# A change to a kernel

A Trainium2 kernel in raw Bass. Each change is traced through the code before it is run; then its result is given, and at the end why.

## The inputs

From the reference program:

~~~python
kernel_name = 'mk_adj_resnorm_d1_adj_r2_9a4e15'
_drawn_inputs = setup_inputs
def setup_inputs(seed: int=0):
    np.random.seed(seed)
    _w = jnp.asarray
    def _rec_inputs():
        import jax
        import jax.numpy as jnp
        _gk = jax.random.key(seed)
        x = 7.22e-05 + 1 * jax.random.normal(jax.random.fold_in(_gk, 1), (128, 128, 512), jnp.float32)
        _a = jax.random.bernoulli(jax.random.fold_in(_gk, 2), 0.03125, (128, 128, 128))
        _a = jnp.logical_or(_a, jnp.eye(128, dtype=bool))
        adj = _a.astype(jnp.int32)
        return (x, adj)
    x, adj = _rec_inputs()
    def _L0_gnn_setup():
        import jax, jax.numpy as jnp
        import numpy as np
        import math
        D_MODEL = 512
        N_HEADS = 16
        D_HEAD = D_MODEL // N_HEADS
        B, S = (4, 1024)
        key = jax.random.key(seed)
        ks = jax.random.split(key, 10)
        x = jax.random.normal(ks[0], (B, S, D_MODEL), dtype=jnp.float32)
        mask = jax.random.randint(ks[1], (B, S, S), 0, 2, dtype=jnp.int32)
        eye = jnp.eye(S, dtype=jnp.int32)[None]
        mask = jnp.maximum(mask, eye)
        std = 1.0 / math.sqrt(D_MODEL)
        Wq = jax.random.normal(ks[2], (D_MODEL, D_MODEL), dtype=jnp.float32) * std
        Wk = jax.random.normal(ks[3], (D_MODEL, D_MODEL), dtype=jnp.float32) * std
        Wv = jax.random.normal(ks[4], (D_MODEL, D_MODEL), dtype=jnp.float32) * std
        Wo = jax.random.normal(ks[5], (D_MODEL, D_MODEL), dtype=jnp.float32) * std
        bq = jnp.zeros((D_MODEL,), dtype=jnp.float32)
        bk = jnp.zeros((D_MODEL,), dtype=jnp.float32)
        bv = jnp.zeros((D_MODEL,), dtype=jnp.float32)
        bo = jnp.zeros((D_MODEL,), dtype=jnp.float32)
        return {'x': x, 'mask': mask, 'Wq': Wq, 'bq': bq, 'Wk': Wk, 'bk': bk, 'Wv': Wv, 'bv': bv, 'Wo': Wo, 'bo': bo}
    _L0_gnn_all = _L0_gnn_setup()
    _L0_gnn_in = {k: v for k, v in _L0_gnn_all.items() if k in ('Wq', 'bq', 'Wk', 'bk', 'Wv', 'bv', 'Wo', 'bo')}
    del _L0_gnn_all
    return {'x': x, 'adj': adj, 'L0_gnn_Wq': _L0_gnn_in['Wq'], 'L0_gnn_bq': _L0_gnn_in['bq'], 'L0_gnn_Wk': _L0_gnn_in['Wk'], 'L0_gnn_bk': _L0_gnn_in['bk'], 'L0_gnn_Wv': _L0_gnn_in['Wv'], 'L0_gnn_bv': _L0_gnn_in['bv'], 'L0_gnn_Wo': _L0_gnn_in['Wo'], 'L0_gnn_bo': _L0_gnn_in['bo']}
def setup_inputs(seed=0):
    import zlib
    import numpy as np
    out = dict(_drawn_inputs(seed))
    spreads = {'L0_gnn_bq': (0.0, 0.1),
     'L0_gnn_bk': (0.0, 0.1),
     'L0_gnn_bv': (0.0, 0.1),
     'L0_gnn_bo': (0.0, 0.1)}
    factors = {}
    for name, (base, spread) in spreads.items():
        noise = np.random.default_rng([zlib.crc32(name.encode()), seed]).standard_normal(out[name].shape)
        drawn = base * np.exp(spread * noise) if base else spread * noise
        out[name] = jnp.asarray(drawn.astype(out[name].dtype))
    for name, factor in factors.items():
        out[name] = (out[name] * factor).astype(out[name].dtype)
    return out
~~~

## The kernel

This version passes the check below.

~~~python
from contextlib import ExitStack
import concourse.bass as bass
from concourse import mybir
ALU = mybir.AluOpType
ACT = mybir.ActivationFunctionType
F32 = mybir.dt.float32
F32R = mybir.dt.float32r
I32 = mybir.dt.int32
AX_X = mybir.AxisListType.X
P = 128
GB = 4
ROUND = 8
DH = 32
MASKED = -3.0e38
EPS = 1e-5
def gnn_attention(nc, x, adj, Wq, bq, Wk, bk, Wv, bv, Wo, bo, out):
    NB, S, D = x.shape
    KC = D // P
    H = D // DH
    HC = H // KC
    TOK = GB * S
    SCALE = float(DH) ** -0.5
    assert S == P and KC == GB == HC == 4 and NB % ROUND == 0
    FIRST, LAST = -ROUND, NB + 1
    BODY = 3
    ROUNDS = (NB - ROUND - BODY) // ROUND
    TAIL = BODY + ROUND * ROUNDS
    with ExitStack() as ctx:
        def sb(name, shape, dt=F32):
            return ctx.enter_context(nc.sbuf_tensor(name, shape, dt))
        def bank(name, shape):
            return ctx.enter_context(nc.psum_tensor(name, shape, F32))
        def sem(name):
            return ctx.enter_context(nc.semaphore(name))
        w_hi = [sb(f"w{w}_hi", [P, KC, D], F32R) for w in "kqvo"]
        w_lo = [sb(f"w{w}_lo", [P, KC, D], F32R) for w in "kqvo"]
        x_in = sb("x_in", [P, 2, TOK])
        xT_raw = sb("xT_raw", [P, TOK])
        xT_hi = [sb(f"xT_hi{i}", [P, KC, TOK], F32R) for i in range(2)]
        xT_lo = [sb(f"xT_lo{i}", [P, KC, TOK], F32R) for i in range(2)]
        qT = [sb(f"qT{i}", [P, KC, TOK]) for i in range(2)]
        q_hi = sb("q_hi", [P, KC, S], F32R)
        q_lo = sb("q_lo", [P, KC, S], F32R)
        k_blocks_hi = sb("k_blocks_hi", [P, KC, HC * S], F32R)
        k_blocks_lo = sb("k_blocks_lo", [P, KC, HC * S], F32R)
        kT = [sb(f"kT{i}", [P, KC, TOK]) for i in range(2)]
        v = sb("v", [P, ROUND, D])
        probs = [sb(f"probs{i}", [P, H, S]) for i in range(2)]
        probsT = sb("probsT", [P, 2 * HC, S])
        oT_hi = sb("oT_hi", [P, KC, S], F32R)
        oT_lo = sb("oT_lo", [P, KC, S], F32R)
        rows = sb("rows", [P, 2, D])
        adj_in = sb("adj_in", [P, 4, S], I32)
        mask_add = sb("mask_add", [P, 2, S])
        ident = sb("ident", [P, P])
        bq_col = sb("bq_col", [P, KC])
        bq_scaled = sb("bq_scaled", [P, KC])
        bk_col = sb("bk_col", [P, KC])
        bv_all = sb("bv_all", [P, D])
        bo_all = sb("bo_all", [P, D])
        neg_max = sb("neg_max", [P, 2, H])
        exp_sum = sb("exp_sum", [P, 2, H])
        inv_sum = sb("inv_sum", [P, 2, H])
        moments = sb("moments", [P, 2, 6])
        mean_var = sb("mean_var", [P, 2, 2])
        var_eps = sb("var_eps", [P, 2])
        rstd = sb("rstd", [P, 2])
        minus_half = sb("minus_half", [P, 1])
        eps = sb("eps", [P, 1])
        scores = bank("scores", [P, KC, HC * S])
        pT_bank = [bank(f"pT_bank{i}", [P, HC * S]) for i in range(2)]
        bank_a = bank("bank_a", [P, D])
        bank_b = bank("bank_b", [P, D])
        w_loaded = [None] + [sem(f"w{w}_loaded") for w in "qvo"]
        wk_loaded = [sem(f"wk_loaded{i}") for i in range(KC)]
        bqk_loaded, bv_loaded, bo_loaded = sem("bqk_loaded"), sem("bv_loaded"), sem("bo_loaded")
        x_loaded = [sem(f"x_loaded{i}") for i in range(2)]
        x_first_loaded = [sem(f"x_first_loaded{i}") for i in range(2)]
        adj_loaded = [sem(f"adj_loaded{i}") for i in range(4)]
        rows_loaded = [sem(f"rows_loaded{i}") for i in range(2)]
        rows_stored = [sem(f"rows_stored{i}") for i in range(2)]
        cleared = sem("cleared")
        ident_ready = sem("ident_ready")
        wk_hi_ready, wk_lo_ready = sem("wk_hi_ready"), sem("wk_lo_ready")
        w_hi_ready, w_lo_ready = sem("w_hi_ready"), sem("w_lo_ready")
        bq_ready = sem("bq_ready")
        xT_done, xT_hi_ready, xT_lo_ready = sem("xT_done"), sem("xT_hi_ready"), sem("xT_lo_ready")
        q_done, q_ready = sem("q_done"), sem("q_ready")
        k_done, k_ready = sem("k_done"), sem("k_ready")
        v_done, v_ready = sem("v_done"), sem("v_ready")
        q_hi_ready, q_lo_ready, mask_ready = sem("q_hi_ready"), sem("q_lo_ready"), sem("mask_ready")
        o_hi_ready, o_lo_ready = sem("o_hi_ready"), sem("o_lo_ready")
        y_done, y_added, bo_added = sem("y_done"), sem("y_added"), sem("bo_added")
        moments_ready, mean_ready = sem("moments_ready"), sem("mean_ready")
        var_ready, rstd_ready, normed = sem("var_ready"), sem("rstd_ready"), sem("normed")
        k_hi_ready, k_lo_ready = sem("k_hi_ready"), sem("k_lo_ready")
        scores_done, masked = sem("scores_done"), sem("masked")
        max_ready, exp_ready = sem("max_ready"), sem("exp_ready")
        inv_ready, probs_ready = sem("inv_ready"), sem("probs_ready")
        pT_done, pT_ready, o_done = sem("pT_done"), sem("pT_ready"), sem("o_done")
        class Step:
            def __init__(self, n, u):
                self.n, self.u = n, u
                self.peeled = isinstance(n, int)
            def has(self, ahead):
                return not self.peeled or 0 <= ROUND * self.n + self.u + ahead < NB
            def slot(self, ahead, slots):
                return (self.u + ahead) % slots
            def group(self, ahead):
                return (self.u + ahead) // GB % 2
            def tokens(self, ahead):
                return slice((self.u + ahead) % GB * P, ((self.u + ahead) % GB + 1) * P)
            def fills(self, ahead, slots):
                return (ROUND // slots) * self.n + (self.u + ahead) // slots + 1
            def batch(self, ahead):
                return ROUND * self.n + (self.u + ahead)
        def wait(eng, semaphore, step, ahead, per=1, more=0):
            if step.peeled:
                upto = per * step.batch(ahead) + (more if per > 1 else 1)
                upto = min(upto, per * NB)
                if upto > 0:
                    eng.wait_ge(semaphore, upto)
            else:
                eng.wait_ge(semaphore, per * ROUND * step.n + (per * (step.u + ahead) + (more if per > 1 else 1)))
        def run(eng, do_step):
            for s in range(FIRST, BODY):
                do_step(Step(s // ROUND, s % ROUND))
            with eng.Fori(0, ROUNDS) as n:
                for u in range(BODY, BODY + ROUND):
                    do_step(Step(n, u))
            for s in range(TAIL, LAST + 1):
                do_step(Step(s // ROUND, s % ROUND))
        block = ctx.enter_context(nc.Block())
        @block.sync
        def _(sp):
            staging = [probs[0][:], probs[1][:], v[:, :GB, :], v[:, GB:, :]]
            def load_x(batch, c, dst, loaded):
                blocks = x[bass.ds(batch, GB)].rearrange("b (k t) (c q f) -> c q t (b k) f", t=DH, q=HC, f=DH)
                for q in range(HC):
                    sp.dma_start(dst[DH * q:DH * (q + 1), :].rearrange("t (b f) -> t b f", f=DH),
                                 blocks[c, q]).then_inc(loaded, 16)
            def load_weight(w, dram):
                flat = staging[w].rearrange("p a b -> p (a b)").rearrange("p (c n) -> p c n", c=KC)
                sp.dma_start(flat, dram.rearrange("(c p) n -> p c n", p=P)).then_inc(w_loaded[w], 16)
            for c in range(KC):
                load_x(0, c, x_in[:, c, :] if c < 2 else rows[:, c - 2, :],
                       x_loaded[c] if c < 2 else x_first_loaded[c - 2])
                sp.dma_start(staging[0].rearrange("p a b -> p (a b)")[:, c * D:(c + 1) * D],
                             Wk[c * P:(c + 1) * P, :]).then_inc(wk_loaded[c], 16)
            sp.dma_start(bk_col[:], bk.rearrange("(c p) -> p c", p=P),
                         allow_slow_non_contiguous=True).then_inc(bqk_loaded, 16)
            sp.dma_start(bq_col[:], bq.rearrange("(c p) -> p c", p=P),
                         allow_slow_non_contiguous=True).then_inc(bqk_loaded, 16)
            load_weight(1, Wq)
            def step(st):
                u = st.u
                if st.has(-1):
                    slot = st.slot(-1, 2)
                    if st.peeled and st.batch(-1) < 2:
                        wait(sp, xT_done, st, 3)
                    else:
                        sp.wait_ge(rows_stored[slot], 16 * (st.fills(-1, 2) - 1))
                    sp.dma_start(rows[:, slot, :],
                                 x[bass.ds(st.batch(-1), 1)].rearrange("b t d -> t (b d)")
                                 ).then_inc(rows_loaded[slot], 16)
                c = (u + 2) % KC
                if st.has(10 - c) and not (st.peeled and st.batch(0) < FIRST + 2):
                    wait(sp, xT_done, st, 8)
                    load_x(st.batch(10 - c), c, x_in[:, c % 2, :], x_loaded[c % 2])
                if st.peeled and st.batch(0) == FIRST + 2:
                    load_weight(2, Wv)
                    sp.dma_start(bv_all[:], bv.partition_broadcast(P)).then_inc(bv_loaded, 16)
                if st.peeled and st.batch(0) == FIRST + 3:
                    load_weight(3, Wo)
                    sp.dma_start(bo_all[:], bo.partition_broadcast(P)).then_inc(bo_loaded, 16)
                if st.has(4):
                    slot = st.slot(4, 4)
                    wait(sp, mask_ready, st, 0)
                    sp.dma_start(adj_in[:, slot, :], adj[bass.ds(st.batch(4), 1)].rearrange("b q k -> q (b k)")
                                 ).then_inc(adj_loaded[slot], 16)
                if st.has(-2):
                    slot = st.slot(-2, 2)
                    wait(sp, normed, st, -2)
                    sp.dma_start(out[bass.ds(st.batch(-2), 1)].rearrange("b t d -> t (b d)"),
                                 rows[:, slot, :]).then_inc(rows_stored[slot], 16)
            run(sp, step)
            for slot in range(2):
                sp.wait_ge(rows_stored[slot], 16 * (NB // 2))
        @block.gpsimd
        def _(pool):
            nc.gpsimd.memset(ident[:], 0.0).then_inc(cleared, 1)
            nc.gpsimd.memset(minus_half[:], -0.5).then_inc(cleared, 1)
            nc.gpsimd.memset(eps[:], EPS).then_inc(cleared, 1)
            pool.wait_ge(cleared, 3)
            nc.gpsimd.affine_select(out=ident[:], in_=ident[:], compare_op=ALU.not_equal, fill=1.0, base=0,
                                    pattern=[[-1, P]], channel_multiplier=1).then_inc(ident_ready, 1)
            nc.gpsimd.memset(k_blocks_hi[:].bitcast(F32), 0.0).then_inc(cleared, 1)
            nc.gpsimd.memset(k_blocks_lo[:].bitcast(F32), 0.0).then_inc(cleared, 1)
            pool.wait_ge(cleared, 5)
            def k_low(st, j):
                rows_j, keys_j = slice(DH * j, DH * (j + 1)), slice(j * S, (j + 1) * S)
                wait(pool, k_lo_ready, st, 1, per=4, more=j)
                wait(pool, k_hi_ready, st, 1, per=4, more=j + 1)
                nc.gpsimd.tensor_tensor(k_blocks_lo[rows_j, :, keys_j], kT[st.group(1)][rows_j, :, st.tokens(1)],
                                        k_blocks_hi[rows_j, :, keys_j].bitcast(F32),
                                        ALU.subtract).then_inc(k_lo_ready, 1)
            def step(st):
                wait(pool, k_lo_ready, st, 0, per=4, more=4)
                if st.has(1):
                    pool.wait_ge(adj_loaded[st.slot(1, 4)], 16 * st.fills(1, 4))
                    wait(pool, masked, st, -1, per=4, more=4)
                if st.has(-2):
                    slot = st.slot(-2, 2)
                    if st.peeled and st.batch(-2) == 0:
                        pool.wait_ge(bo_loaded, 16)
                    pool.wait_ge(rows_loaded[slot], 16 * st.fills(-2, 2))
                    nc.gpsimd.tensor_tensor(rows[:, slot, :], rows[:, slot, :], bo_all[:],
                                            ALU.add).then_inc(bo_added, 1)
                if st.has(1):
                    nc.gpsimd.tensor_scalar(mask_add[:, st.slot(1, 2), :],
                                            adj_in[:, st.slot(1, 4), :],
                                            0.0, MASKED, ALU.is_equal, ALU.mult).then_inc(mask_ready, 1)
                if st.has(1):
                    wait(pool, mask_ready, st, 1)
                    wait(pool, bo_added, st, -2)
                    k_low(st, 0)
                    k_low(st, 1)
                if st.has(-2):
                    two = st.slot(-2, 2)
                    wait(pool, k_lo_ready, st, 1, per=4, more=2)
                    wait(pool, mean_ready, st, -2)
                    nc.gpsimd.tensor_tensor(var_eps[:, two:two + 1], mean_var[:, two, 1:2], eps[:],
                                            ALU.add).then_inc(var_ready, 1)
                    wait(pool, var_ready, st, -2)
                    nc.gpsimd.tensor_tensor(rstd[:, two:two + 1], var_eps[:, two:two + 1], minus_half[:],
                                            ALU.pow).then_inc(rstd_ready, 1)
                if st.has(1):
                    wait(pool, rstd_ready, st, -2)
                    k_low(st, 2)
                    k_low(st, 3)
            run(pool, step)
        @block.scalar
        def _(act):
            staging = [probs[0][:], probs[1][:], v[:, :GB, :], v[:, GB:, :]]
            def wk_hi(c):
                act.wait_ge(wk_loaded[c], 16)
                nc.scalar.activation(w_hi[0][:, c, :], staging[0].rearrange("p a b -> p (a b)")[:, c * D:(c + 1) * D],
                                     ACT.Copy).then_inc(wk_hi_ready, 1)
            def weight_hi(w):
                act.wait_ge(w_loaded[w], 16)
                nc.scalar.activation(w_hi[w][:].rearrange("p c n -> p (c n)"),
                                     staging[w].rearrange("p a b -> p (a b)"),
                                     ACT.Copy).then_inc(w_hi_ready, 1)
            def exps(st, ahead, c):
                two = st.slot(ahead, 2)
                wait(act, max_ready, st, ahead, per=4, more=c + 1)
                for h in range(HC * c, HC * (c + 1)):
                    last = nc.scalar.activation(probs[two][:, h, :], probs[two][:, h, :], ACT.Exp,
                                                bias=neg_max[:, two, h:h + 1],
                                                accum_out=exp_sum[:, two, h:h + 1])
                last.then_inc(exp_ready, 1)
            def k_high(st, heads):
                for j in heads:
                    rows_j = slice(DH * j, DH * (j + 1))
                    nc.scalar.activation(k_blocks_hi[rows_j, :, j * S:(j + 1) * S],
                                         kT[st.group(1)][rows_j, :, st.tokens(1)],
                                         ACT.Copy).then_inc(k_hi_ready, 1)
            def probsT_out(st, c):
                wait(act, pT_done, st, -1, per=4, more=c + 1)
                if c >= 2:
                    wait(act, o_done, st, -1, per=4, more=c - 1)
                nc.scalar.activation(probsT[:, c % 2 * HC:(c % 2 + 1) * HC, :].rearrange("p h q -> p (h q)"),
                                     pT_bank[c % 2][:], ACT.Copy).then_inc(pT_ready, 1)
            def step(st):
                chunk = st.u % GB
                if st.has(-2):
                    wait(act, o_done, st, -2, per=4, more=4)
                    nc.scalar.activation(oT_hi[:].rearrange("p c q -> p (c q)"), bank_a[:],
                                         ACT.Copy).then_inc(o_hi_ready, 1)
                if st.has(-1):
                    if not st.has(3):
                        exps(st, -1, 2)
                    exps(st, -1, 3)
                if st.has(8):
                    if chunk == 0:
                        wait(act, v_done, st, 3)
                    wait(act, xT_done, st, 8)
                    nc.scalar.activation(xT_hi[st.group(8)][:, chunk, :], xT_raw[:],
                                         ACT.Copy).then_inc(xT_hi_ready, 1)
                if st.peeled and st.batch(0) < -GB:
                    wk_hi(chunk)
                if st.peeled and st.batch(0) == -GB - 1:
                    weight_hi(1)
                if st.peeled and st.batch(0) == -GB:
                    act.wait_ge(bqk_loaded, 32)
                    act.wait_ge(bq_ready, 1)
                if st.has(-1) and not st.has(4):
                    for c in range(KC):
                        probsT_out(st, c)
                if st.has(0):
                    exps(st, 0, 0)
                if st.has(4):
                    wait(act, k_done, st, 4)
                    nc.scalar.activation(kT[st.group(4)][:, chunk, :], bank_a[:], ACT.Identity,
                                         bias=bk_col[:, chunk:chunk + 1]).then_inc(k_ready, 1)
                if st.peeled and st.batch(0) == -GB:
                    weight_hi(2)
                if st.peeled and st.batch(0) == -GB + 1:
                    weight_hi(3)
                if st.has(1):
                    if st.peeled and st.batch(0) == -1:
                        act.wait_ge(cleared, 5)
                    wait(act, k_ready, st, 4)
                    wait(act, scores_done, st, 0, per=4, more=4)
                    k_high(st, (0, 1))
                if st.has(0):
                    exps(st, 0, 1)
                if st.has(1):
                    k_high(st, (2, 3))
                if st.has(-1) and st.has(4):
                    probsT_out(st, 0)
                    probsT_out(st, 1)
                if st.has(4):
                    wait(act, q_done, st, 4)
                    nc.scalar.activation(qT[st.group(4)][:, chunk, :], bank_b[:], ACT.Identity,
                                         bias=bq_scaled[:, chunk:chunk + 1], scale=SCALE).then_inc(q_ready, 1)
                if st.has(1):
                    wait(act, q_ready, st, 4)
                    nc.scalar.activation(q_hi[:], qT[st.group(1)][:, :, st.tokens(1)],
                                         ACT.Copy).then_inc(q_hi_ready, 1)
                if st.has(-1) and st.has(4):
                    probsT_out(st, 2)
                    probsT_out(st, 3)
                if st.has(0) and st.has(4):
                    exps(st, 0, 2)
            run(act, step)
        @block.vector
        def _(dve):
            staging = [probs[0][:], probs[1][:], v[:, :GB, :], v[:, GB:, :]]
            def wk_lo(c):
                dve.wait_ge(wk_hi_ready, c + 1)
                nc.vector.tensor_tensor(w_lo[0][:, c, :], staging[0].rearrange("p a b -> p (a b)")[:, c * D:(c + 1) * D],
                                        w_hi[0][:, c, :].bitcast(F32), ALU.subtract).then_inc(wk_lo_ready, 1)
            def weight_lo(w):
                dve.wait_ge(w_hi_ready, w)
                nc.vector.tensor_tensor(w_lo[w][:].rearrange("p c n -> p (c n)"),
                                        staging[w].rearrange("p a b -> p (a b)"),
                                        w_hi[w][:].bitcast(F32).rearrange("p c n -> p (c n)"),
                                        ALU.subtract).then_inc(w_lo_ready, 1)
            def masked_scores(st, c):
                two = st.slot(0, 2)
                wait(dve, scores_done, st, 0, per=4, more=c + 1)
                nc.vector.tensor_tensor(probs[two][:, HC * c:HC * (c + 1), :],
                                        scores[:, c, :].rearrange("p (j k) -> p j k", j=HC),
                                        mask_add[:, two, :].unsqueeze(1).broadcast_to([P, HC, S]),
                                        ALU.add).then_inc(masked, 1)
            def maxima(st, c):
                two = st.slot(0, 2)
                wait(dve, masked, st, 0, per=4, more=c + 1)
                nc.vector.tensor_reduce(neg_max[:, two, HC * c:HC * (c + 1)],
                                        probs[two][:, HC * c:HC * (c + 1), :], axis=AX_X, op=ALU.max,
                                        negate=True).then_inc(max_ready, 1)
            def normalise(st, ahead, c):
                two = st.slot(ahead, 2)
                heads = slice(HC * c, HC * (c + 1))
                wait(dve, exp_ready, st, ahead, per=4, more=c + 1)
                nc.vector.reciprocal(inv_sum[:, two, heads], exp_sum[:, two, heads]).then_inc(inv_ready, 1)
                wait(dve, inv_ready, st, ahead, per=4, more=c + 1)
                nc.vector.tensor_tensor(probs[two][:, heads, :], probs[two][:, heads, :],
                                        inv_sum[:, two, heads].unsqueeze(2).broadcast_to([P, HC, S]),
                                        ALU.mult).then_inc(probs_ready, 1)
            def step(st):
                chunk, two = st.u % GB, st.slot(0, 2)
                slot = half = st.slot(-2, 2)
                if st.has(-2):
                    wait(dve, o_hi_ready, st, -2)
                    nc.vector.tensor_tensor(oT_lo[:].rearrange("p c q -> p (c q)"), bank_a[:],
                                            oT_hi[:].bitcast(F32).rearrange("p c q -> p (c q)"),
                                            ALU.subtract).then_inc(o_lo_ready, 1)
                if st.has(8):
                    src = x_in[:, chunk % 2, :]
                    if st.peeled and st.batch(8) in (2, 3):
                        src = rows[:, chunk - 2, :]
                        dve.wait_ge(x_first_loaded[chunk - 2], 16 * HC)
                    elif st.peeled and st.batch(8) < 2:
                        dve.wait_ge(x_loaded[chunk], 16 * HC)
                    else:
                        dve.wait_ge(x_loaded[chunk % 2], 16 * HC * (st.fills(8, 2) - 1))
                    wait(dve, xT_lo_ready, st, 7)
                    nc.vector.transpose(xT_raw[:], src).then_inc(xT_done, 1)
                if st.has(0):
                    wait(dve, mask_ready, st, 0)
                    masked_scores(st, 0)
                    masked_scores(st, 1)
                    maxima(st, 0)
                    maxima(st, 1)
                    masked_scores(st, 2)
                    masked_scores(st, 3)
                if st.has(-1):
                    normalise(st, -1, 2)
                    normalise(st, -1, 3)
                if st.has(0):
                    maxima(st, 2)
                if st.has(-2):
                    wait(dve, y_done, st, -2)
                    wait(dve, bo_added, st, -2)
                    nc.vector.tensor_tensor(rows[:, slot, :], bank_b[:], rows[:, slot, :],
                                            ALU.add).then_inc(y_added, 1)
                    wait(dve, y_added, st, -2)
                    nc.vector.bn_stats(moments[:, half, :], rows[:, slot, :]).then_inc(moments_ready, 1)
                if st.has(-2):
                    wait(dve, moments_ready, st, -2)
                if st.has(0):
                    maxima(st, 3)
                if st.has(-2):
                    nc.vector.bn_aggr(mean_var[:, half, :], moments[:, half, :]).then_inc(mean_ready, 1)
                if st.has(8):
                    wait(dve, xT_hi_ready, st, 8)
                    nc.vector.tensor_tensor(xT_lo[st.group(8)][:, chunk, :],
                                            xT_raw[:],
                                            xT_hi[st.group(8)][:, chunk, :].bitcast(F32),
                                            ALU.subtract).then_inc(xT_lo_ready, 1)
                if st.peeled and st.batch(0) < -GB:
                    wk_lo(chunk)
                if st.peeled and st.batch(0) == -GB - 1:
                    dve.wait_ge(bqk_loaded, 32)
                    nc.vector.tensor_scalar(bq_scaled[:], bq_col[:], SCALE, None, ALU.mult).then_inc(bq_ready, 1)
                    weight_lo(1)
                if st.peeled and st.batch(0) == -GB:
                    weight_lo(2)
                    dve.wait_ge(bv_loaded, 16)
                if st.peeled and st.batch(0) == -GB + 1:
                    weight_lo(3)
                if st.has(0):
                    normalise(st, 0, 0)
                    normalise(st, 0, 1)
                if st.has(-2):
                    wait(dve, rstd_ready, st, -2)
                    nc.vector.tensor_scalar(rows[:, slot, :], rows[:, slot, :], mean_var[:, half, 0:1],
                                            rstd[:, half:half + 1], ALU.subtract, ALU.mult).then_inc(normed, 1)
                if st.has(1):
                    wait(dve, q_hi_ready, st, 1)
                    nc.vector.tensor_tensor(q_lo[:], qT[st.group(1)][:, :, st.tokens(1)], q_hi[:].bitcast(F32),
                                            ALU.subtract).then_inc(q_lo_ready, 1)
                if st.has(4):
                    wait(dve, v_done, st, 4)
                    nc.vector.tensor_tensor(v[:, st.slot(4, ROUND), :], bank_b[:], bv_all[:],
                                            ALU.add).then_inc(v_ready, 1)
            run(dve, step)
        @block.tensor
        def _(pe):
            pe.wait_ge(ident_ready, 1)
            def three_passes(dst, left, right, before_chunk=lambda c: None):
                for c in range(KC):
                    before_chunk(c)
                    for a, b in ((0, 0), (0, 1), (1, 0)):
                        last = nc.tensor.matmul(dst, left[a](c), right[b](c), start=(c == 0 and a == b),
                                                stop=(c == KC - 1 and a == 1))
                return last
            def scores_of(st, c):
                wait(pe, masked, st, -1, per=4, more=c + 1)
                nc.tensor.matmul(scores[:, c, :], q_hi[:, c, :], k_blocks_hi[:, c, :], start=True, stop=False)
                nc.tensor.matmul(scores[:, c, :], q_hi[:, c, :], k_blocks_lo[:, c, :], start=False, stop=False)
                nc.tensor.matmul(scores[:, c, :], q_lo[:, c, :], k_blocks_hi[:, c, :], start=False,
                                 stop=True).then_inc(scores_done, 1)
            def probs_transposed(st, c):
                two = st.slot(-1, 2)
                wait(pe, probs_ready, st, -1, per=4, more=c + 1)
                wait(pe, pT_ready, st, -1, per=4, more=c - 1)
                for j in range(HC):
                    last = nc.tensor.transpose(pT_bank[c % 2][:, j * S:(j + 1) * S],
                                               probs[two][:, HC * c + j, :], ident[:])
                last.then_inc(pT_done, 1)
            def attention_out(st, c):
                wait(pe, pT_ready, st, -1, per=4, more=c + 1)
                for j in range(HC):
                    h = HC * c + j
                    last = nc.tensor.matmul(bank_a[DH * j:DH * (j + 1), c * S:(c + 1) * S],
                                            v[:, st.slot(-1, ROUND), DH * h:DH * (h + 1)],
                                            probsT[:, c % 2 * HC + j, :], start=True, stop=True,
                                            tile_position=(0, DH * j))
                last.then_inc(o_done, 1)
            def step(st):
                chunk = st.u % GB
                cols = st.tokens(0)
                g = st.group(4)
                if st.has(0):
                    wait(pe, k_lo_ready, st, 0, per=4, more=4)
                    wait(pe, q_lo_ready, st, 0)
                    for c in range(KC):
                        scores_of(st, c)
                if st.has(4):
                    first = st.peeled and st.batch(4) == 0
                    if chunk == 0 and not first:
                        wait(pe, xT_lo_ready, st, 7)
                    if st.has(-2):
                        wait(pe, o_lo_ready, st, -2)
                    else:
                        wait(pe, k_ready, st, 3)
                    def chunk_ready(c):
                        if first:
                            pe.wait_ge(xT_lo_ready, c + 1)
                            pe.wait_ge(wk_lo_ready, c + 1)
                    three_passes(bank_a[:], [lambda c: w_hi[0][:, c, cols], lambda c: w_lo[0][:, c, cols]],
                                 [lambda c: xT_hi[g][:, c, :], lambda c: xT_lo[g][:, c, :]],
                                 chunk_ready).then_inc(k_done, 1)
                if st.has(-2):
                    if st.peeled and st.batch(-2) == 0:
                        pe.wait_ge(w_lo_ready, 3)
                    wait(pe, o_lo_ready, st, -2)
                    wait(pe, v_ready, st, 3)
                    wait(pe, y_added, st, -3)
                    three_passes(bank_b[:], [lambda c: oT_hi[:, c, :], lambda c: oT_lo[:, c, :]],
                                 [lambda c: w_hi[3][:, c, :], lambda c: w_lo[3][:, c, :]]).then_inc(y_done, 1)
                if st.has(-1):
                    probs_transposed(st, 0)
                    probs_transposed(st, 1)
                if st.has(4):
                    if st.peeled and st.batch(4) == 0:
                        pe.wait_ge(w_lo_ready, 1)
                    wait(pe, y_added, st, -2)
                    wait(pe, v_ready, st, 3)
                    three_passes(bank_b[:], [lambda c: w_hi[1][:, c, cols], lambda c: w_lo[1][:, c, cols]],
                                 [lambda c: xT_hi[g][:, c, :], lambda c: xT_lo[g][:, c, :]]).then_inc(q_done, 1)
                if st.has(-1):
                    wait(pe, k_ready, st, 4)
                    wait(pe, o_lo_ready, st, -2)
                    wait(pe, v_ready, st, -1)
                    attention_out(st, 0)
                    attention_out(st, 1)
                    probs_transposed(st, 2)
                    probs_transposed(st, 3)
                if st.has(4):
                    wait(pe, q_ready, st, 4)
                    if st.peeled and st.batch(4) == 0:
                        pe.wait_ge(w_lo_ready, 2)
                    three_passes(bank_b[:], [lambda c: xT_hi[g][:, c, cols], lambda c: xT_lo[g][:, c, cols]],
                                 [lambda c: w_hi[2][:, c, :], lambda c: w_lo[2][:, c, :]]).then_inc(v_done, 1)
                if st.has(-1):
                    attention_out(st, 2)
                    attention_out(st, 3)
            run(pe, step)
_INS = ['x', 'adj', 'L0_gnn_Wq', 'L0_gnn_bq', 'L0_gnn_Wk', 'L0_gnn_bk', 'L0_gnn_Wv', 'L0_gnn_bv',
        'L0_gnn_Wo', 'L0_gnn_bo']
def kernel(**inputs):
    import numpy as _np
    import concourse.bacc as _bacc
    from concourse import mybir as _mybir
    from concourse.bass_utils import run_bass_kernel_spmd as _run
    nc = _bacc.Bacc("TRN2", target_bir_lowering=False, num_devices=1)
    arrays, args = {}, []
    for name in _INS:
        a = _np.ascontiguousarray(inputs[name])
        arrays[f"in_{name}_dram"] = a
        args.append(nc.dram_tensor(f"in_{name}_dram", a.shape, _mybir.dt.from_np(a.dtype), kind="ExternalInput").ap())
    shape = arrays["in_x_dram"].shape
    args.append(nc.dram_tensor("out_dram", shape, _mybir.dt.float32, kind="ExternalOutput").ap())
    gnn_attention(nc, *args)
    r = _run(nc, [arrays], core_ids=[0])
    return r.results[0]["out_dram"]
~~~

## The check

Each version is built for the chip and then run in the instruction-level simulator with its race detector on. The run must end, and the outputs must be finite and agree with the reference within bounds. A version can fail by a data race, a semaphore race, a deadlock, NaN or inf, wrong values, a read of memory that it has not written, or a refusal by the build. The simulator fills memory that was never written with NaN and refuses most reads of bytes that still belong to an earlier tile. The race detector takes semaphore waits and drains, with what follows from them, as order. Queue order serves between TensorE's matmuls and transposes, except in the row-tile case below; on another engine it does not order a compute instruction's write after an earlier compute instruction's read, whatever the distance. It also counts as data races, when nothing orders them, two engines on one PSUM bank and 32-partition quadrant, reads included; two matmuls from different row tiles of one tiling mode into one bank and quadrant; and two Pool instructions in which different Q7 cores both read or both write the same 16 partitions, the cores being counted from each operand's start partition. A wait on an engine's compute instruction covers its earlier compute instructions. Most reads of SBUF or PSUM bytes last written under another tensor's name are refused, padding included.

## Change 1, to the kernel above

~~~diff
--- before.py
+++ after.py
@@ -71,8 +71,7 @@
         pT_bank = [bank(f"pT_bank{i}", [P, HC * S]) for i in range(2)]
         bank_a = bank("bank_a", [P, D])
         bank_b = bank("bank_b", [P, D])
-        w_loaded = [None] + [sem(f"w{w}_loaded") for w in "qvo"]
-        wk_loaded = [sem(f"wk_loaded{i}") for i in range(KC)]
+        w_loaded = [[sem(f"w{w}_loaded{i}") for i in range(KC)] for w in "kqvo"]
         bqk_loaded, bv_loaded, bo_loaded = sem("bqk_loaded"), sem("bv_loaded"), sem("bo_loaded")
         x_loaded = [sem(f"x_loaded{i}") for i in range(2)]
         x_first_loaded = [sem(f"x_first_loaded{i}") for i in range(2)]
@@ -81,7 +80,6 @@
         rows_stored = [sem(f"rows_stored{i}") for i in range(2)]
         cleared = sem("cleared")
         ident_ready = sem("ident_ready")
-        wk_hi_ready, wk_lo_ready = sem("wk_hi_ready"), sem("wk_lo_ready")
         w_hi_ready, w_lo_ready = sem("w_hi_ready"), sem("w_lo_ready")
         bq_ready = sem("bq_ready")
         xT_done, xT_hi_ready, xT_lo_ready = sem("xT_done"), sem("xT_hi_ready"), sem("xT_lo_ready")
@@ -98,6 +96,8 @@
         max_ready, exp_ready = sem("max_ready"), sem("exp_ready")
         inv_ready, probs_ready = sem("inv_ready"), sem("probs_ready")
         pT_done, pT_ready, o_done = sem("pT_done"), sem("pT_ready"), sem("o_done")
+        def w_staged(w, c):
+            return probs[w][:, HC * c:HC * (c + 1), :].rearrange("p h k -> p (h k)") if w < 2 else v[:, GB * (w - 2) + c, :]
         class Step:
             def __init__(self, n, u):
                 self.n, self.u = n, u
@@ -122,6 +122,8 @@
                     eng.wait_ge(semaphore, upto)
             else:
                 eng.wait_ge(semaphore, per * ROUND * step.n + (per * (step.u + ahead) + (more if per > 1 else 1)))
+        def v_bank(st):
+            return bank_b if st.has(-1) else pT_bank[0]
         def run(eng, do_step):
             for s in range(FIRST, BODY):
                 do_step(Step(s // ROUND, s % ROUND))
@@ -133,20 +135,18 @@
         block = ctx.enter_context(nc.Block())
         @block.sync
         def _(sp):
-            staging = [probs[0][:], probs[1][:], v[:, :GB, :], v[:, GB:, :]]
             def load_x(batch, c, dst, loaded):
                 blocks = x[bass.ds(batch, GB)].rearrange("b (k t) (c q f) -> c q t (b k) f", t=DH, q=HC, f=DH)
                 for q in range(HC):
                     sp.dma_start(dst[DH * q:DH * (q + 1), :].rearrange("t (b f) -> t b f", f=DH),
                                  blocks[c, q]).then_inc(loaded, 16)
-            def load_weight(w, dram):
-                flat = staging[w].rearrange("p a b -> p (a b)").rearrange("p (c n) -> p c n", c=KC)
-                sp.dma_start(flat, dram.rearrange("(c p) n -> p c n", p=P)).then_inc(w_loaded[w], 16)
+            def load_weight(w, dram, chunks=range(KC)):
+                for c in chunks:
+                    sp.dma_start(w_staged(w, c), dram[c * P:(c + 1) * P, :]).then_inc(w_loaded[w][c], 16)
             for c in range(KC):
                 load_x(0, c, x_in[:, c, :] if c < 2 else rows[:, c - 2, :],
                        x_loaded[c] if c < 2 else x_first_loaded[c - 2])
-                sp.dma_start(staging[0].rearrange("p a b -> p (a b)")[:, c * D:(c + 1) * D],
-                             Wk[c * P:(c + 1) * P, :]).then_inc(wk_loaded[c], 16)
+                load_weight(0, Wk, [c])
             sp.dma_start(bk_col[:], bk.rearrange("(c p) -> p c", p=P),
                          allow_slow_non_contiguous=True).then_inc(bqk_loaded, 16)
             sp.dma_start(bq_col[:], bq.rearrange("(c p) -> p c", p=P),
@@ -241,16 +241,10 @@
             run(pool, step)
         @block.scalar
         def _(act):
-            staging = [probs[0][:], probs[1][:], v[:, :GB, :], v[:, GB:, :]]
-            def wk_hi(c):
-                act.wait_ge(wk_loaded[c], 16)
-                nc.scalar.activation(w_hi[0][:, c, :], staging[0].rearrange("p a b -> p (a b)")[:, c * D:(c + 1) * D],
-                                     ACT.Copy).then_inc(wk_hi_ready, 1)
-            def weight_hi(w):
-                act.wait_ge(w_loaded[w], 16)
-                nc.scalar.activation(w_hi[w][:].rearrange("p c n -> p (c n)"),
-                                     staging[w].rearrange("p a b -> p (a b)"),
-                                     ACT.Copy).then_inc(w_hi_ready, 1)
+            def weight_hi(w, chunks=range(KC)):
+                for c in chunks:
+                    act.wait_ge(w_loaded[w][c], 16)
+                    nc.scalar.activation(w_hi[w][:, c, :], w_staged(w, c), ACT.Copy).then_inc(w_hi_ready, 1)
             def exps(st, ahead, c):
                 two = st.slot(ahead, 2)
                 wait(act, max_ready, st, ahead, per=4, more=c + 1)
@@ -265,6 +259,9 @@
                     nc.scalar.activation(k_blocks_hi[rows_j, :, j * S:(j + 1) * S],
                                          kT[st.group(1)][rows_j, :, st.tokens(1)],
                                          ACT.Copy).then_inc(k_hi_ready, 1)
+            def q_high(st):
+                nc.scalar.activation(q_hi[:], qT[st.group(1)][:, :, st.tokens(1)],
+                                     ACT.Copy).then_inc(q_hi_ready, 1)
             def probsT_out(st, c):
                 wait(act, pT_done, st, -1, per=4, more=c + 1)
                 if c >= 2:
@@ -278,8 +275,6 @@
                     nc.scalar.activation(oT_hi[:].rearrange("p c q -> p (c q)"), bank_a[:],
                                          ACT.Copy).then_inc(o_hi_ready, 1)
                 if st.has(-1):
-                    if not st.has(3):
-                        exps(st, -1, 2)
                     exps(st, -1, 3)
                 if st.has(8):
                     if chunk == 0:
@@ -288,15 +283,29 @@
                     nc.scalar.activation(xT_hi[st.group(8)][:, chunk, :], xT_raw[:],
                                          ACT.Copy).then_inc(xT_hi_ready, 1)
                 if st.peeled and st.batch(0) < -GB:
-                    wk_hi(chunk)
+                    weight_hi(0, [chunk])
                 if st.peeled and st.batch(0) == -GB - 1:
                     weight_hi(1)
                 if st.peeled and st.batch(0) == -GB:
                     act.wait_ge(bqk_loaded, 32)
                     act.wait_ge(bq_ready, 1)
-                if st.has(-1) and not st.has(4):
-                    for c in range(KC):
-                        probsT_out(st, c)
+                if not st.has(4):
+                    if st.has(-1):
+                        probsT_out(st, 0)
+                        probsT_out(st, 1)
+                    if st.has(1):
+                        wait(act, scores_done, st, 0, per=4, more=4)
+                        k_high(st, range(HC))
+                        q_high(st)
+                    if st.has(0):
+                        exps(st, 0, 0)
+                    if st.has(-1):
+                        probsT_out(st, 2)
+                        probsT_out(st, 3)
+                    if st.has(0):
+                        exps(st, 0, 1)
+                        exps(st, 0, 2)
+                    return
                 if st.has(0):
                     exps(st, 0, 0)
                 if st.has(4):
@@ -317,7 +326,7 @@
                     exps(st, 0, 1)
                 if st.has(1):
                     k_high(st, (2, 3))
-                if st.has(-1) and st.has(4):
+                if st.has(-1):
                     probsT_out(st, 0)
                     probsT_out(st, 1)
                 if st.has(4):
@@ -326,27 +335,20 @@
                                          bias=bq_scaled[:, chunk:chunk + 1], scale=SCALE).then_inc(q_ready, 1)
                 if st.has(1):
                     wait(act, q_ready, st, 4)
-                    nc.scalar.activation(q_hi[:], qT[st.group(1)][:, :, st.tokens(1)],
-                                         ACT.Copy).then_inc(q_hi_ready, 1)
-                if st.has(-1) and st.has(4):
+                    q_high(st)
+                if st.has(-1):
                     probsT_out(st, 2)
                     probsT_out(st, 3)
-                if st.has(0) and st.has(4):
+                if st.has(0):
                     exps(st, 0, 2)
             run(act, step)
         @block.vector
         def _(dve):
-            staging = [probs[0][:], probs[1][:], v[:, :GB, :], v[:, GB:, :]]
-            def wk_lo(c):
-                dve.wait_ge(wk_hi_ready, c + 1)
-                nc.vector.tensor_tensor(w_lo[0][:, c, :], staging[0].rearrange("p a b -> p (a b)")[:, c * D:(c + 1) * D],
-                                        w_hi[0][:, c, :].bitcast(F32), ALU.subtract).then_inc(wk_lo_ready, 1)
-            def weight_lo(w):
-                dve.wait_ge(w_hi_ready, w)
-                nc.vector.tensor_tensor(w_lo[w][:].rearrange("p c n -> p (c n)"),
-                                        staging[w].rearrange("p a b -> p (a b)"),
-                                        w_hi[w][:].bitcast(F32).rearrange("p c n -> p (c n)"),
-                                        ALU.subtract).then_inc(w_lo_ready, 1)
+            def weight_lo(w, chunks=range(KC)):
+                for c in chunks:
+                    dve.wait_ge(w_hi_ready, KC * w + c + 1)
+                    nc.vector.tensor_tensor(w_lo[w][:, c, :], w_staged(w, c), w_hi[w][:, c, :].bitcast(F32),
+                                            ALU.subtract).then_inc(w_lo_ready, 1)
             def masked_scores(st, c):
                 two = st.slot(0, 2)
                 wait(dve, scores_done, st, 0, per=4, more=c + 1)
@@ -377,6 +379,9 @@
                     nc.vector.tensor_tensor(oT_lo[:].rearrange("p c q -> p (c q)"), bank_a[:],
                                             oT_hi[:].bitcast(F32).rearrange("p c q -> p (c q)"),
                                             ALU.subtract).then_inc(o_lo_ready, 1)
+                if st.has(-1) and not st.has(4):
+                    normalise(st, -1, 2)
+                    normalise(st, -1, 3)
                 if st.has(8):
                     src = x_in[:, chunk % 2, :]
                     if st.peeled and st.batch(8) in (2, 3):
@@ -396,7 +401,7 @@
                     maxima(st, 1)
                     masked_scores(st, 2)
                     masked_scores(st, 3)
-                if st.has(-1):
+                if st.has(-1) and st.has(4):
                     normalise(st, -1, 2)
                     normalise(st, -1, 3)
                 if st.has(0):
@@ -421,7 +426,7 @@
                                             xT_hi[st.group(8)][:, chunk, :].bitcast(F32),
                                             ALU.subtract).then_inc(xT_lo_ready, 1)
                 if st.peeled and st.batch(0) < -GB:
-                    wk_lo(chunk)
+                    weight_lo(0, [chunk])
                 if st.peeled and st.batch(0) == -GB - 1:
                     dve.wait_ge(bqk_loaded, 32)
                     nc.vector.tensor_scalar(bq_scaled[:], bq_col[:], SCALE, None, ALU.mult).then_inc(bq_ready, 1)
@@ -444,15 +449,17 @@
                                             ALU.subtract).then_inc(q_lo_ready, 1)
                 if st.has(4):
                     wait(dve, v_done, st, 4)
-                    nc.vector.tensor_tensor(v[:, st.slot(4, ROUND), :], bank_b[:], bv_all[:],
+                    nc.vector.tensor_tensor(v[:, st.slot(4, ROUND), :], v_bank(st)[:], bv_all[:],
                                             ALU.add).then_inc(v_ready, 1)
             run(dve, step)
         @block.tensor
         def _(pe):
             pe.wait_ge(ident_ready, 1)
-            def three_passes(dst, left, right, before_chunk=lambda c: None):
+            def three_passes(dst, left, right, first_use_of=None):
                 for c in range(KC):
-                    before_chunk(c)
+                    if first_use_of is not None:
+                        pe.wait_ge(w_lo_ready, KC * first_use_of + c + 1)
+                        pe.wait_ge(xT_lo_ready, c + 1)
                     for a, b in ((0, 0), (0, 1), (1, 0)):
                         last = nc.tensor.matmul(dst, left[a](c), right[b](c), start=(c == 0 and a == b),
                                                 stop=(c == KC - 1 and a == 1))
@@ -483,6 +490,7 @@
             def step(st):
                 chunk = st.u % GB
                 cols = st.tokens(0)
+                first = st.peeled and st.batch(4) == 0
                 g = st.group(4)
                 if st.has(0):
                     wait(pe, k_lo_ready, st, 0, per=4, more=4)
@@ -490,38 +498,34 @@
                     for c in range(KC):
                         scores_of(st, c)
                 if st.has(4):
-                    first = st.peeled and st.batch(4) == 0
                     if chunk == 0 and not first:
                         wait(pe, xT_lo_ready, st, 7)
                     if st.has(-2):
                         wait(pe, o_lo_ready, st, -2)
                     else:
                         wait(pe, k_ready, st, 3)
-                    def chunk_ready(c):
-                        if first:
-                            pe.wait_ge(xT_lo_ready, c + 1)
-                            pe.wait_ge(wk_lo_ready, c + 1)
                     three_passes(bank_a[:], [lambda c: w_hi[0][:, c, cols], lambda c: w_lo[0][:, c, cols]],
                                  [lambda c: xT_hi[g][:, c, :], lambda c: xT_lo[g][:, c, :]],
-                                 chunk_ready).then_inc(k_done, 1)
+                                 first_use_of=0 if first else None).then_inc(k_done, 1)
                 if st.has(-2):
                     if st.peeled and st.batch(-2) == 0:
-                        pe.wait_ge(w_lo_ready, 3)
+                        pe.wait_ge(w_lo_ready, KC * 4)
                     wait(pe, o_lo_ready, st, -2)
                     wait(pe, v_ready, st, 3)
                     wait(pe, y_added, st, -3)
                     three_passes(bank_b[:], [lambda c: oT_hi[:, c, :], lambda c: oT_lo[:, c, :]],
                                  [lambda c: w_hi[3][:, c, :], lambda c: w_lo[3][:, c, :]]).then_inc(y_done, 1)
                 if st.has(-1):
+                    if st.peeled and st.batch(-1) == 0:
+                        wait(pe, v_ready, st, 3)
                     probs_transposed(st, 0)
                     probs_transposed(st, 1)
                 if st.has(4):
-                    if st.peeled and st.batch(4) == 0:
-                        pe.wait_ge(w_lo_ready, 1)
                     wait(pe, y_added, st, -2)
                     wait(pe, v_ready, st, 3)
                     three_passes(bank_b[:], [lambda c: w_hi[1][:, c, cols], lambda c: w_lo[1][:, c, cols]],
-                                 [lambda c: xT_hi[g][:, c, :], lambda c: xT_lo[g][:, c, :]]).then_inc(q_done, 1)
+                                 [lambda c: xT_hi[g][:, c, :], lambda c: xT_lo[g][:, c, :]],
+                                 first_use_of=1 if first else None).then_inc(q_done, 1)
                 if st.has(-1):
                     wait(pe, k_ready, st, 4)
                     wait(pe, o_lo_ready, st, -2)
@@ -531,11 +535,13 @@
                     probs_transposed(st, 2)
                     probs_transposed(st, 3)
                 if st.has(4):
-                    wait(pe, q_ready, st, 4)
-                    if st.peeled and st.batch(4) == 0:
-                        pe.wait_ge(w_lo_ready, 2)
-                    three_passes(bank_b[:], [lambda c: xT_hi[g][:, c, cols], lambda c: xT_lo[g][:, c, cols]],
-                                 [lambda c: w_hi[2][:, c, :], lambda c: w_lo[2][:, c, :]]).then_inc(v_done, 1)
+                    if st.has(-1):
+                        wait(pe, q_ready, st, 4)
+                    else:
+                        wait(pe, v_ready, st, 3)
+                    three_passes(v_bank(st)[:], [lambda c: xT_hi[g][:, c, cols], lambda c: xT_lo[g][:, c, cols]],
+                                 [lambda c: w_hi[2][:, c, :], lambda c: w_lo[2][:, c, :]],
+                                 first_use_of=2 if first else None).then_inc(v_done, 1)
                 if st.has(-1):
                     attention_out(st, 2)
                     attention_out(st, 3)
~~~

### Trace

1. The diff in order.
 - Semaphores: `w_loaded` becomes 4x4; `wk_loaded`, `wk_hi_ready` and `wk_lo_ready` go.
 - `w_staged(w, c)` names slices of `probs[w]` or `v`. `v_bank(st)` gives `bank_b`, or `pT_bank[0]` while `has(-1)` is false.
 - Sync queue: weights load per chunk.
 - Scalar: `weight_hi` per chunk; `q_high` factored out; a new tail branch for `not st.has(4)` with a `return`; `exps(st, -1, 2)` goes.
 - Vector: `weight_lo` per chunk; the tail's `normalise(st, -1, 2..3)` moves earlier; v is evacuated from `v_bank`.
 - Tensor: `three_passes` takes `first_use_of`; `w_lo_ready` thresholds change; a `v_ready` wait comes before the first transposes; the v passes wait on `q_ready` only if `has(-1)`, else on `v_ready`.

2. Staging addresses. `probs[w]` is [128, 16, 128]. Chunk c is heads 4c to 4c+3, 512 columns, the same bytes as the old flat slice. For w=2 the slots of `v` are 0 to 3, for w=3 they are 4 to 7, as before. Each chunk has its own semaphore reaching 16 once. The semaphore total is about 69 of the 256 on the core, of which some are reserved. This closes.

3. Counts of `w_hi_ready`. Scalar issues w=0 chunks 0 to 3 in steps -8 to -5 (counts 1 to 4), w=1 at step -5 (5 to 8), w=2 at -4 (9 to 12), w=3 at -3 (13 to 16). Vector waits for `KC * w + c + 1` in the same order. `w_lo_ready` counts identically. The output projection waits for 16. All thresholds match.

4. Can v at slots 0 to 3 overwrite staged Wv too early? v of batch 0 is written by Vector at step -4 after `v_done`, whose passes waited for `w_lo_ready` 9 to 12, so the copies into hi and lo are complete. v of batch 4 goes to slot 4 at step 0. Its `v_done` is 5, and Vector's own w=3 reads ended at step -3. For completion, `k_lo_ready` and `q_lo_ready` lead Tensor through Vector's step -1 work before the step 0 scores, so `v_done` 5 carries those reads. This closes.

5. Handover of `pT_bank[0]`. `has(-1)` is false for steps -4 to 0, so v of batches 0 to 4 uses that bank. At step 1 `st.batch(-1) == 0` holds and Tensor waits for `v_ready` at batch(3)=4, that is 5, before `probs_transposed(st, 0)`. All five evacuations are then done. Among themselves, step -3's v passes wait for `v_ready` 1, step -2's for 2, and so on. This bank is safe.

6. The wait removed from the v passes was `wait(pe, q_ready, st, 4)`. It protected `bank_b` between q and v. Did it also protect the next q? Formerly v followed q in `bank_b`, and `v_ready` therefore stood after `q_ready`. Now v is elsewhere for steps -4 to 0, so the next q passes need some order after Scalar's read of `bank_b` for the previous q.

7. Tensor's waits at step -3 (u=5, chunk 1). `has(0)` is false. `chunk == 0` is false. `has(-2)` is false, so `wait(pe, k_ready, st, 3)`: batch(3)=0, giving `k_ready` 1. The k passes run with `first_use_of=None`, no further wait. Then `wait(pe, y_added, st, -2)`: batch -5, upto is negative, no wait. `wait(pe, v_ready, st, 3)`: value 1. Then the q passes of step -3 write `bank_b` with `start` set.

8. Does `k_ready` 1 cover the q read of step -4? On Scalar at step -4 the order is: xT_hi, the k evacuation (`k_ready` 1), `weight_hi(2)`, then the read of `bank_b` with `q_ready` 1. The q read comes after `k_ready` 1, so it is not covered.

9. Does `v_ready` 1 cover it? Vector at step -4: the transpose, xT_lo after `xT_hi_ready` 5, `weight_lo(2)` after `w_hi_ready` 9 to 12, the `bv_loaded` wait, then `wait(dve, v_done, st, 4)` and the add. `has(1)` is false (batch -3), so there is no `q_hi_ready` wait. The latest Scalar instruction known there is `weight_hi(2)` chunk 3, before the q read. `v_done` 1 comes from Tensor passes that waited for `w_lo_ready` 12, `xT_lo_ready` 4 and `v_ready` (upto 0, none). Neither leads through `q_ready`.

10. Earlier Tensor waits at step -4 also precede that read: `w_lo_ready` 5 to 12 and `xT_lo_ready` 1 to 4. Scalar's read of step -4's q in `bank_b` and Tensor's write of step -3's q there therefore have no order in either direction. They cover all 128 partitions of one bank. The Trainium skill's PSUM page says that two engines on one bank and quadrant at once collide, and that the hardware does not arbitrate.

11. Step -2 checked the same way. `k_ready` 2 covers only step -4's q read. `v_ready` 2 from Vector's step -3 goes through `weight_lo(3)` (`w_hi_ready` 16), which on Scalar precedes step -3's q read. Again unordered. From step -1 Vector waits for `q_hi_ready` before its v add, so step 0's q is covered through `v_ready` 4; step -1's own q, which relies on `v_ready` 3 from step -2, is not.

12. Tail, steps 124 to 129. The dropped `k_ready` and `q_ready` waits on Scalar: Tensor at step 123 waited for `k_ready` and `q_ready` 128, and `scores_done` of step 124 carries both to Scalar before `k_high` and `q_high`. Each `exps(st, 0, 2)` now runs in its own step for every batch, and `exps(st, -1, 3)` follows in the next, so `exp_ready` stays 4 per batch.

13. Cycles in the tail: Vector's early `normalise(st, -1, 2)` needs `exp_ready` from Scalar's previous step, and chunk 3 needs `max_ready` already issued. Scalar's `probsT_out(st, 2)` needs `o_done` from `attention_out(st, 0)`, which needs only `pT_ready` and `o_lo_ready`, both issued earlier. No cycle.

14. Weighing: counts, staging, bank handover and tail close. The missing order on `bank_b` in the prologue holds on every schedule for a detector that, between two engines, takes only waits and drains, with what follows from them, as order, and it is met before any output. Actual timing may leave values right, since k passes separate the two accesses. The forecast is a data race on `bank_b`, Scalar's q read against Tensor's next q write.

Verdict before the run: it fails with a data race (chance of passing: 4 in 100).

### Result

The version failed with a data race.

~~~text
PsumBankConflict: PSUM bank conflict (core 0): PE WRITE(bank_b) and the earlier Activation READ(bank_b) both use PSUM bank 7, partitions 0-31, and nothing orders them: the earlier instruction is Activation instruction #19 and engine PE is only synchronized with Activation instructions through #18.
Prior Instruction I-1399 : ACT Activation wait:S[q_done]>=1 out=[dt.float32@qT0_set:[[2048, 128], [1, 512]]] in=[dt.float32@bank_b_set:[[512, 128], [1, 512]], dt.float32@bq_scaled_set:[[4, 128], [1, 1]], 0.1767766952966369, 0] func=ActivationFunctionType.Identity  update:S[q_ready]++1
Current Instruction I-4127 :  PE Matmult wait:S[v_ready]>=1 out=[dt.float32@bank_b_set:[[512, 128], [1, 512]]] in=[dt.float32r@xT_hi0_set:[[2048, 128], [1, 512]], dt.float32r@wq_hi_set+128:[[2048, 128], [1, 128]]] start_tensor_calc=True stop_tensor_calc=False tile_size=(128, 128) tile_position=(0, 0) 
~~~

## Trying a fix

Steps 8 to 10 found this: Activation instruction #19 is Scalar's `bank_b` read behind `q_done` 1, and PE's write behind `v_ready` 1 knows Activation only through #18. Step 11 has its repeats. The q passes need the previous step's `q_ready`.

~~~diff
--- before.py
+++ after.py
@@ -522,4 +522,5 @@
                     probs_transposed(st, 1)
                 if st.has(4):
+                    wait(pe, q_ready, st, 3)
                     wait(pe, y_added, st, -2)
                     wait(pe, v_ready, st, 3)
~~~

At steps -3, -2 and -1 the wait asks for `q_ready` 1, 2 and 3, each attached to the read that must finish. At step -4 it drops out. Later it asks for a read already covered. Scalar needs only the earlier `q_done` to reach each count, so no cycle appears. The remaining risk is a second fault in the bank handover or the reordered tail, though the counts there close. Chance of passing: 90 in 100.

The patched version passed the check.

The run confirms that the patched version passes every check; it was not run on a chip. The patch cures the fault and keeps the whole change: only overlap that `bank_b` forbids is given up, and the v and k passes may still run beside Scalar's q read. "Scalar needs only the earlier `q_done`" is false: its queue first passes `xT_done` and `k_done`, at step -4 also `bqk_loaded`, `bq_ready` and `w_loaded[2]`, and at step -3 `w_loaded[3]`. None of these depends on the new wait for the same `q_ready` count, so the finding of no cycle stands. Vector could instead wait for `q_ready` before its v add.

## Why change 1 failed

The deciding rule, that unordered accesses by two engines to one bank and quadrant are an error, comes from the check; the Trainium skill's PSUM page asks for semaphores between such accesses.

Before the change, `wait(pe, q_ready, st, 4)` before every v pass put Scalar's read of `bank_b` ahead of those passes, and so ahead of the next q passes.

A chip has the same missing order. The skill page says it does not arbitrate, and overlap corrupts data or raises a collision. Whether the 12 k matmuls between would hide it is not run.

The trace in hindsight. The forecast was right. Step 9 decided it: "the latest Scalar instruction known there is `weight_hi(2)` chunk 3". Step 7 had the Tensor wait that the message prints.

Step 13 is false where it says `attention_out(st, 0)` "needs only `pT_ready` and `o_lo_ready`". The code also waits there for `k_ready` at ahead 4, capped at 128 in the tail, and for `v_ready` of batch(-1). Both are already met in the tail, so its no-cycle finding is unchanged.

The result confirms the race at step -3. Those that step 11 names at steps -2 and -1 were not reached; the patched version orders them with `q_ready` 2 and 3.

To carry over. When one use of a shared PSUM bank moves to another bank and its wait changes, check that the next writer of the old bank is still ordered after that bank's last reader, by its own wait or through others, especially in peeled steps where other waits are skipped.
